# A change to a kernel

A Trainium2 kernel in raw Bass. Each change is traced through the code before it is run; then its result is given, and at the end why.

## The inputs

From the reference program:

~~~python
kernel_name = 'mk_gnn_ffn_d2_gnn_r16_ad7b88'
~~~

The reference program's inputs, by name, type and shape:

~~~text
x: float32 [6250, 256]
src: int32 [100000]
dst: int32 [100000]
edge_weight: float32 [100000]
L0_gnn_W: float32 [256, 256]
L0_gnn_bias: float32 [256]
L0_gnn_gamma: float32 [256]
L0_gnn_beta: float32 [256]
L0_ffn_attention_mask: float32 [8, 1, 1, 256]
L0_ffn_wr: float32 [256, 1]
L0_ffn_br: float32 [1]
L0_ffn_w1: float32 [256, 1024]
L0_ffn_b1: float32 [1024]
L0_ffn_w2: float32 [1024, 256]
L0_ffn_b2: float32 [256]
L1_gnn_W1: float32 [256, 256]
L1_gnn_b1: float32 [256]
L1_gnn_W2: float32 [256, 256]
L1_gnn_b2: float32 [256]
L1_gnn_eps: float32 [1]
L1_gnn_offset: float32 [256]
L1_gnn_scale: float32 [256]
L1_ffn_Wr: float32 [256, 8]
L1_ffn_br: float32 [8]
L1_ffn_ln_g: float32 [8, 256]
L1_ffn_ln_b: float32 [8, 256]
L1_ffn_W1: float32 [8, 256, 1024]
L1_ffn_b1: float32 [8, 1024]
L1_ffn_W2: float32 [8, 1024, 256]
L1_ffn_b2: float32 [8, 256]
~~~

## The kernel

This version passes the check below. Parts that the changes do not touch are left out, as marked.

~~~python
from contextlib import ExitStack, contextmanager
import concourse.bass as bass
from concourse import mybir
ALU = mybir.AluOpType
ACT = mybir.ActivationFunctionType
AX = mybir.AxisListType
F32 = mybir.dt.float32
I32 = mybir.dt.int32
U32 = mybir.dt.uint32
F32R = mybir.dt.float32r
BF16 = mybir.dt.bfloat16
P = 128
D = 256
KD = D // P
N = 6250
NT = -(-N // P)
NLAST = N - (NT - 1) * P
E = 100000
# ... lines 19 to 25 left out
RUN = 8
# ... lines 27 to 30 left out
CHUNKS = (E + NT * (P - 1 + RUN - 1)) // P
TRASH = P * CHUNKS
RECORDS = TRASH + RUNS_D * P * RUN
GB = 16
GSEM = 4
STEPS = CHUNKS // GB
BANK = 512
GROUP = 7
GROUPS = NT // GROUP
TOPK = max(1, int(0.5 * N)) - 1
NE = 8
# ... lines 42 to 44 left out
MTILES = (2 * NT * P + NE * (MT - 1)) // MT
SC = MTILES * MT // P
MIN_PAIRS = 2 * NT * P // (2 * MT)
# ... lines 48 to 53 stand in the diff
        self.engine, self.sem, self.base, self.n = engine, sem, 0, 0
    def __call__(self, instruction):
        self.n += 1
        instruction.then_inc(self.sem, 1)
        self.engine.wait_ge(self.sem, self.base + self.n)
    @contextmanager
    def loop(self, first, last, per):
        start = self.base + self.n
        with self.engine.Fori(first, last) as i:
            self.base, self.n = (i - first) * per + start, 0
            yield i
            assert self.n == per, self.n
        self.base, self.n = start + (last - first) * per, 0
def wait(engine, sem, value):
    if not (isinstance(value, int) and value <= 0):
        engine.wait_ge(sem, value)
def build(nc, x, src, dst, edge_weight, g0_w, g0_bias, g0_gamma, g0_beta, f0_wr, f0_br, f0_w1, f0_b1, f0_w2, f0_b2,
          g1_w1, g1_b1, g1_w2, g1_b2, g1_eps, g1_offset, g1_scale, m_wr, m_br, m_g, m_b, m_w1, m_b1, m_w2, m_b2, out):
    dram = lambda name, shape, dt=F32: nc.dram_tensor(name, shape, dt, kind="Internal").ap()
    table = [dram("table0", (NT * P, D)), dram("table1", (NT * P, D))]
# ... lines 74 to 80 stand in the diff
    ctx = ExitStack()
    with ctx:
        def sem(name):
            return ctx.enter_context(nc.semaphore(name))
        def sb(name, shape, dt=F32, at=None):
            return (at or ctx).enter_context(nc.sbuf_tensor(name, shape, dt))
        s = Steps(nc.vector, sem("vector_step"))
        dma_open = sem("indirect_dma_open")
        psum = ctx.enter_context(nc.psum_tensor("psum", [P, 8, BANK], F32))
        X = sb("X", [P, NT + 1, D])
        ident = sb("ident", [P, P])
        columns = sb("columns", [P, P])
        before = sb("before", [P, P])
        ones = sb("ones", [P, P])
# ... lines 95 to 102 stand in the diff
        tile_pairs = sb("tile_pairs", [P, 1], I32)
        node_of = sb("node_of", [P, SC], I32)
        home_of = sb("home_of", [P, SC], I32)
        share_of = sb("share_of", [P, SC])
        wgt = sb("wgt", [P, NT])
# ... lines 108 to 112 left out
        def row(of, t):
            return of[:, bass.ds(t, 1), :].rearrange("p a d -> p (a d)")
        def group_rows(of, g):
            return of[:, bass.ts(g, GROUP), :]
        def each_group(body):
            for g in range(GROUPS):
                body(g, g, g > 0)
# ... lines 120 to 126 left out
        def row_stats(dve, steps, rows):
            with steps.loop(0, GROUPS, 1) as g:
                for m in range(GROUP):
                    ins = dve.bn_stats(row(stats, g * GROUP + m), row(rows, g * GROUP + m))
                steps(ins)
            row_moments(dve, steps)
        def row_moments(dve, steps):
            mean, var = moments[:, :, 0], moments[:, :, 1]
# ... lines 135 to 140 left out
        var_ready, root_ready = sem("var_ready"), sem("root_ready")
        def row_rstd(dve, steps, eps, n):
            dve.tensor_scalar(rstd[:], moments[:, :, 1], eps, None, ALU.add).then_inc(var_ready, 1)
            dve.wait_ge(root_ready, n)
            steps(dve.reciprocal(rstd[:], rstd[:]))
        def row_root(act, n):
            act.wait_ge(var_ready, n)
            act.activation(rstd[:], rstd[:], ACT.Sqrt).then_inc(root_ready, 1)
# ... lines 149 to 152 left out
        with ExitStack() as scope, nc.Block() as block:
# ... lines 154 to 213 left out
            permuted, across_kept, turned, rec_kept = (sem(w) for w in ("permuted", "across_kept", "records_turned", "rec_kept"))
            scattered = [sem("scattered0"), sem("scattered1")]
            scale_ready, xn_ready = sem("x_scale_ready"), sem("xn_ready")
            stored = [sem(f"xn_stored{u}") for u in range(4)]
# ... lines 218 to 419 left out
            def _(act):
# ... lines 421 to 423 left out
                for g in range(NG):
# ... lines 425 to 435 left out
                    for t in tiles_in(g):
                        if t >= 4:
                            act.wait_ge(stored[t % 4], 16 * (t // 4))
                        act.activation(xn[:, t % 4, :], row(X, t), ACT.Identity, bias=minus_mean[:, t:t + 1],
                                       scale=rstd[:, t:t + 1]).then_inc(xn_ready, 1)
            @block.tensor
            def _(pe):
# ... lines 443 to 478 left out
                def turn(g):
                    pe.wait_ge(across_kept, g + 1)
                    if g >= 1:
                        pe.wait_ge(rec_kept, g)
                    pe.transpose(psum[:, 4, 0:2 * SLOT_C], across[:, g % 2, :], ident[0:2 * SLOT_C, 0:2 * SLOT_C]).then_inc(turned, 1)
# ... lines 484 to 515 left out
        with ExitStack() as scope, nc.Block() as block:
# ... lines 517 to 520 left out
            turned, ends_made, weights_made, fields_out = (sem(w) for w in ("fields_turned", "ends_made", "weights_made", "fields_out"))
# ... lines 522 to 535 left out
            def _(pe):
                for b in range(7):
# ... lines 538 to 543 left out
                    if b in (3, 6):
                        ins.then_inc(turned, 1)
            @block.vector
            def _(dve):
                for h, (lo, hi) in enumerate(HALVES):
                    dve.wait_ge(turned, h + 1)
# ... lines 550 to 557 left out
            def _(act):
                for h, (lo, hi) in enumerate(HALVES):
                    act.wait_ge(turned, h + 1)
                    act.copy(weight[:, lo:hi], psum[:, 2 + h, 0:hi - lo]).then_inc(weights_made, 1)
        class FinishedTile:
            def __init__(self, here, name):
                self.rows = here("rows", [P, D])
                self.staged, self.turned = sem(name + "staged"), sem(name + "tile_turned")
            def stage(self, act, k, t):
                wait(act, self.turned, k)
                act.copy(self.rows[:], row(A, t)).then_inc(self.staged, 1)
            def turn(self, pe, k, bank_free, times):
                wait(pe, bank_free, times)
                pe.wait_ge(self.staged, k + 1)
                for i in range(KD):
                    ins = pe.transpose(psum[:, 7, i * P:(i + 1) * P], self.rows[:, i * P:(i + 1) * P], ident[:])
                ins.then_inc(self.turned, 1)
        class NodeRows:
            def __init__(self, here):
# ... lines 577 to 579 left out
                self.loaded = sem("g0_w_in")
                self.xt_out, self.across, self.made, self.made_out = (sem("g0_" + w) for w in ("xt_out", "across", "made", "made_out"))
                self.counted = sem("g0_counted")
            def load(self, sp):
                sp.dma_start(self.w[:], g0_w.rearrange("(k p) n -> p k n", p=P)).then_inc(self.loaded, 16)
            def turn(self, pe, k):
                self.tile.turn(pe, k, self.made_out, k)
            def keep_turned(self, act, k):
                act.wait_ge(self.tile.turned, k + 1)
                act.copy(self.xt[:].rearrange("p k n -> p (k n)"), psum[:, 7, 0:D]).then_inc(self.xt_out, 1)
# ... lines 590 to 604 left out
            def count_nodes(self, dve, t, nodes):
                for i in range(KD):
                    ins = dve.bn_stats(node_stats[:, i, bass.ds(t, 1), :].rearrange("p a s -> p (a s)"),
                                       psum[:, 7, D + i * P:D + i * P + nodes])
                ins.then_inc(self.counted, 1)
            def keep_result(self, act, k, t):
                act.wait_ge(self.made, k + 1)
# ... lines 612 to 621 stand in the diff
                self.xt, self.hidden = here("xt", [P, KD, P]), here("hidden", [P, KD, P])
                self.result, self.centred = here("result", [P, D]), here("centred", [P, D])
                self.stat, self.mean_var, self.root = here("stat", [P, 6]), here("mean_var", [P, 2]), here("root", [P, 1])
                self.loaded = sem("g1_params")
                self.xt_out = sem("g1_xt_out")
                self.hid, self.hid_out, self.made, self.made_out = (sem("g1_" + w) for w in ("hid", "hid_out", "made", "made_out"))
                self.var_ready, self.root_ready = sem("g1_var"), sem("g1_root")
                self.step, self.stat_open = sem("g1_tile_step"), sem("g1_stat_open")
            def load(self, sp):
                sp.dma_start(self.w1[:], g1_w1.rearrange("(k p) n -> p k n", p=P)).then_inc(self.loaded, 16)
                sp.dma_start(self.w2[:], g1_w2.rearrange("(k p) n -> p k n", p=P)).then_inc(self.loaded, 16)
                sp.dma_start(self.b1[:], g1_b1).then_inc(self.loaded, 16)
# ... lines 634 to 639 stand in the diff
                act.wait_ge(self.tile.turned, k + 1)
                act.copy(self.xt[:].rearrange("p k n -> p (k n)"), psum[:, 7, 0:D]).then_inc(self.xt_out, 1)
# ... lines 642 to 661 left out
            def root_of(self, act, k):
                act.wait_ge(self.var_ready, k + 1)
                act.activation(self.root[:], self.root[:], ACT.Sqrt).then_inc(self.root_ready, 1)
            def steps_of(self, dve, k, done):
# ... lines 666 to 671 stand in the diff
                done(dve.bn_stats(self.stat[:], self.result[:]))
                dve.sem_inc(self.stat_open, 1)
                done(dve.bn_aggr(self.mean_var[:], self.stat[:]))
                done(dve.scalar_tensor_tensor(self.centred[:], self.result[:], self.mean_var[:, 0:1], self.scale[:],
                                              ALU.subtract, ALU.mult))
                dve.tensor_scalar(self.root[:], self.mean_var[:, 1:2], 1e-10, None, ALU.add).then_inc(self.var_ready, 1)
            def add(self, dve, k, t):
                done = self.steps_of(dve, k, 3)
# ... lines 680 to 685 stand in the diff
                    ins = dve.tensor_tensor(group_rows(X, g), group_rows(X, g), self.offset[:].unsqueeze(1).to_broadcast([P, GROUP, D]),
                                            ALU.add)
                s(ins)
        def order_finishes(dve):
            chunk_tile_n = chunk_tile[0:1, 0:CHUNKS].rearrange("a (n g) -> a n g", g=GB)[:, :, 0]
# ... lines 691 to 695 left out
            s(dve.scalar_tensor_tensor(complete[:], finished[:, 0:STEPS], -float(NT), complete[:], ALU.add, ALU.mult))
            s(dve.tensor_scalar(finish_tile[:, 0:STEPS], complete[:], float(NT), None, ALU.add))
            last = finished[:, STEPS:STEPS + 1]
            s(dve.tensor_scalar(last, last, float(NT - 1), None, ALU.min))
            s(dve.tensor_copy(finish_tile[:, STEPS:STEPS + 1], last))
# ... lines 701 to 707 stand in the diff
                here = lambda what, shape, dt=F32: sb(name + what, shape, dt, scope)
                got = here("got", [P, 2, GB, D])
                route = here("route", [P, 2, GB, P])
                added = sem(name + "added")
# ... lines 712 to 716 left out
                def tile_to_finish(n, engine):
                    return nc.values_load(finish_tile[0:1, n:n + 1], engines=(engine,), min_val=0, max_val=NT,
                                          skip_runtime_bounds_check_because="the order is clamped to the tiles")
                def left_over(engine, body):
                    first_left = engine.value_load(finish_tile[0:1, STEPS:STEPS + 1], min_val=0, max_val=NT - 1)
                    ahead = engine.value_load(finish_tile[0:1, STEPS + 1:STEPS + 2], min_val=FINISHES - (NT - 1), max_val=FINISHES)
                    with engine.Fori(first_left, NT) as t:
                        body(t + ahead, t)
                    return ahead + (NT - 1)
# ... lines 726 to 731 stand in the diff
                        u = n % 2
                        for g in range(GROUPS_OF):
                            if n >= 2:
                                pool.wait_ge(pairs_summed, ((n - 2) * GB + (g + 1) * GSEM) // 2)
                            pool.sem_inc(dma_open, 1)
# ... lines 737 to 742 left out
                def _(dve):
# ... lines 744 to 749 left out
                    def add_sums(n, g):
# ... lines 751 to 756 left out
                        for j in range(GSEM):
# ... lines 758 to 761 left out
                            dve.wait_ge(added, c + 1)
                            dve.tensor_tensor(to, to, sums_of(c), ALU.add).then_inc(added, 1)
# ... lines 764 to 770 left out
                    dve.engine_nop().then_inc(added, 1)
                    for n in range(STEPS):
                        for g in range(GROUPS_OF):
                            add_sums(n, g)
                            if not through_mlp and n >= 2 and g == 0:
                                tiles_of.count(dve, n - 2, tile_to_finish(n - 1, mybir.EngineType.DVE))
# ... lines 777 to 790 stand in the diff
                        last = left_over(dve, lambda k, t: tiles_of.count(dve, k, t))
                        dve.wait_ge(tiles_of.made_out, last + 1)
                        tiles_of.count_nodes(dve, NT - 1, NLAST)
                @block.tensor
                def _(pe):
                    pe.wait_ge(tiles_of.loaded, tiles_of.LOADS * 16 if through_mlp else 16)
                    for n in range(STEPS):
                        u = n % 2
                        for g in range(GROUPS_OF):
                            pe.wait_ge(routed, n * GROUPS_OF + g + 1)
                            pe.wait_ge(gathered[u][g], (uses + n // 2 + 1) * (16 * GSEM))
                            for j in range(g * GSEM, (g + 1) * GSEM):
                                c = n * GB + j
                                if c % 2 == 0 and c >= 2 * BANKS:
                                    pe.wait_ge(added, c - 2 * BANKS + 3)
                                ins = pe.matmul(sums_of(c), route[:, u, j, :], got[:, u, j, :], start=True, stop=True)
                                if c % 2 == 1:
# ... lines 808 to 823 stand in the diff
                            tiles_of.turn(pe, k)
                            tiles_of.first_product(pe, k)
                            tiles_of.second_product(pe, k)
                        left_over(pe, products)
                @block.scalar
                def _(act):
                    if through_mlp:
                        act.wait_ge(tiles_of.loaded, tiles_of.LOADS * 16)
                    for n in range(1, STEPS):
                        act.wait_ge(added, n * GB + 1)
                        t = tile_to_finish(n, mybir.EngineType.Activation)
                        tiles_of.tile.stage(act, n - 1, t)
# ... lines 836 to 862 stand in the diff
                            tiles_of.keep_result(act, k, t)
                        tiles_of.keep_result(act, FINISHES - 1, previous)
                        left_over(act, finish)
        aggregate(table[0], "g0_", False, source, local, weight)
        field_scope.close()
        class Turn:
            def __init__(self, name, scope, groups=2):
                self.ring = sb(name + "ring", [P, groups, GROUP, D], at=scope)
                self.ready, self.turned, self.out = sem(name + "ring_ready"), sem(name + "turned"), sem(name + "turned_out")
            def normalise(self, dve, g, u):
                for m in range(GROUP):
                    ins = normalise_tile(dve, self.ring[:, u, m, :], X, g * GROUP + m)
                ins.then_inc(self.ready, 1)
            def turn(self, pe, g, u, m, again):
                if m == 0:
                    pe.wait_ge(self.ready, g + 1)
                if again:
                    pe.wait_ge(self.out, g * GROUP + (m + 1 - GROUP))
                for k in range(KD):
                    ins = pe.transpose(psum[:, m, k * P:(k + 1) * P], self.ring[:, u, m, k * P:(k + 1) * P], ident[:])
                ins.then_inc(self.turned, 1)
        class TokenWeights:
            def __init__(self, scope):
# ... lines 886 to 892 left out
                self.loaded, self.high, self.low = sem("f0_weights"), sem("f0_weights_hi"), sem("f0_weights_lo")
            def load(self, sp):
                sp.dma_start(self.ht[:].rearrange("p (k n) -> p k n", k=KD), f0_w1.rearrange("(k p) n -> p k n", p=P)).then_inc(self.loaded, 16)
                sp.dma_start(self.w2[:].rearrange("p (k n) -> p k n", k=HB), f0_w2.rearrange("(k p) n -> p k n", p=P)).then_inc(self.loaded, 16)
                sp.dma_start(self.b1[:], f0_b1).then_inc(self.loaded, 16)
                sp.dma_start(self.b2[:], f0_b2.rearrange("(a n) -> a n", a=1)).then_inc(self.loaded, 16)
            def split_high(self, act):
                act.wait_ge(self.loaded, 64)
                act.copy(self.w1_hi[:], self.ht[:]).then_inc(self.high, 1)
                act.copy(self.w2_hi[:], self.w2[:]).then_inc(self.high, 1)
                act.copy(self.b2_hi[:], self.b2[:]).then_inc(self.high, 1)
                act.copy(self.ones_r[:], ones[0:1, :]).then_inc(self.high, 1)
            def split_low(self, pool):
                pool.wait_ge(self.high, 4)
                pool.tensor_tensor(self.w1_lo[:], self.ht[:], self.w1_hi[:], ALU.subtract).then_inc(self.low, 1)
                pool.tensor_tensor(self.w2_lo[:], self.w2[:], self.w2_hi[:], ALU.subtract).then_inc(self.low, 1)
                pool.tensor_tensor(self.b2_lo[:], self.b2[:], self.b2_hi[:], ALU.subtract).then_inc(self.low, 1)
# ... lines 910 to 913 left out
        with ExitStack() as scope, nc.Block() as block:
# ... lines 915 to 919 left out
            wr = here("wr", [P, D])
            scored = here("scored", [P, GROUP, D])
            turn = Turn("ln1_", scope)
            params = sem("bn_params")
# ... lines 924 to 926 left out
            def _(sp):
                for to, of in ((gamma, g0_gamma), (beta, g0_beta), (bias, g0_bias)):
                    sp.dma_start(to[:], of).then_inc(params, 16)
                sp.dma_start(wr[:], f0_wr.partition_broadcast(P)).then_inc(params, 16)
                sp.dma_start(f0_br_row[:], f0_br.partition_broadcast(P)).then_inc(params, 16)
                token.load(sp)
                sp.wait_ge(params, 80)
            @block.scalar
            def _(act):
                act.wait_ge(var_ready, 2)
                act.activation(root[:], root[:], ACT.Sqrt).then_inc(root_ready, 1)
                token.split_high(act)
                row_root(act, 3)
                def turn_out(g, u, again):
                    for m in range(GROUP):
                        act.wait_ge(turn.turned, g * GROUP + (m + 1))
                        act.copy(AT[:, :, bass.ds((g * GROUP + m) * P, P)], psum[:, m, 0:D].rearrange("p (k n) -> p k n", k=KD)
                                 ).then_inc(turn.out, 1)
                over_groups(act, turn_out)
            @block.gpsimd
            def _(pool):
                token.split_low(pool)
                def residual(g, u, again):
                    pool.wait_ge(turn.ready, g + 1)
                    pool.tensor_tensor(group_rows(X, g), group_rows(X, g), turn.ring[:, u, :, :], ALU.add).then_inc(ring_used, 1)
                over_groups(pool, residual)
            @block.tensor
            def _(pe):
# ... lines 955 to 960 left out
                pe.wait_ge(params, 80)
                over_groups(pe, lambda g, u, again: [turn.turn(pe, g, u, m, u or again) for m in range(GROUP)])
            @block.vector
            def _(dve):
# ... lines 965 to 967 left out
                dve.wait_ge(params, 80)
                dve.tensor_scalar(root[:], node_moments[:, :, 1], 1e-5, None, ALU.add).then_inc(var_ready, 1)
                s(dve.tensor_tensor(shift[:], node_moments[:, :, 0], bias[:], ALU.add))
                s(dve.tensor_tensor(shift[:], bias[:], shift[:], ALU.subtract))
                dve.wait_ge(root_ready, 2)
# ... lines 973 to 992 left out
                def normalise(g, u, again):
                    if again:
                        dve.wait_ge(turn.turned, g * GROUP - GROUP)
                        dve.wait_ge(ring_used, g - 1)
                    turn.normalise(dve, g, u)
                    dve.wait_ge(turn.ready, g + 1)
                    dve.tensor_tensor(scored[:], turn.ring[:, u, :, :], wr[:].unsqueeze(1).to_broadcast([P, GROUP, D]),
                                      ALU.mult).then_inc(score_step, 1)
                    dve.wait_ge(score_step, 2 * g + 1)
                    dve.tensor_reduce(wgt[:, bass.ts(g, GROUP)], scored[:], AX.X, ALU.add).then_inc(score_step, 1)
                    dve.wait_ge(score_step, 2 * g + 2)
                over_groups(dve, normalise)
                s(dve.tensor_scalar(wgt[:], wgt[:], f0_br_row[:, 0:1], None, ALU.add))
        class TopK:
            STEPS = 36
# ... lines 1008 to 1077 left out
        with ExitStack() as scope, nc.Block() as block:
# ... lines 1079 to 1111 left out
            def _(pe):
                def work(n, searching, part):
                    if part(1):
                        m, u = part(1)
                        pe.wait_ge(x_ready, m + 1)
                        for b in range(HB):
                            wait(pe, hid_out, m * HB + (b - 3))
# ... lines 1119 to 1125 left out
                    if part(0):
                        m, u = part(0)
                        pe.wait_ge(h_split, (m + 1) * 4)
                        for j in range(2):
                            wait(pe, made_out, 2 * m + (j - 1))
# ... lines 1131 to 1139 left out
            def _(act):
                def work(n, searching, part):
                    if part(2):
                        m, u = part(2)
                        wait(act, hid, HB * (m - 1))
                        act.copy(xt_hi[:, u, :, :], AT[:, :, bass.ts(m, MT)]).then_inc(x_hi_ready, 1)
                    if part(1):
                        m, u = part(1)
                        wait(act, made, 2 * (m - 1))
                        for q in range(4):
                            wait(act, h_split, 4 * (m - 1) + (q + 1))
# ... lines 1151 to 1156 left out
                            act.copy(ht_hi[:, u, of], ht[:, of]).then_inc(h_hi, 1)
# ... lines 1158 to 1166 left out
            def _(pool):
                def work(n, searching, part):
                    if part(2):
                        m, u = part(2)
                        pool.wait_ge(x_hi_ready, m + 1)
                        pool.tensor_tensor(xt_lo[:, u, :, :], AT[:, :, bass.ts(m, MT)], xt_hi[:, u, :, :],
                                           ALU.subtract).then_inc(x_ready, 1)
                    if part(1):
                        m, u = part(1)
                        for q in range(4):
                            of = slice(q * QUARTER, (q + 1) * QUARTER)
                            pool.wait_ge(h_hi, 4 * m + (q + 1))
                            pool.tensor_tensor(ht_lo[:, u, of], ht[:, of], ht_hi[:, u, of], ALU.subtract).then_inc(h_split, 1)
# ... lines 1180 to 1197 left out
        with ExitStack() as scope, nc.Block() as block:
# ... lines 1199 to 1201 left out
            stored = sem("t1_stored")
            turn = Turn("t1_", scope, GROUPS)
            table_rows = table[1].rearrange("(t p) d -> p t d", p=P)
            @block.sync
            def _(sp):
# ... lines 1207 to 1209 left out
                def store(g, u, again):
                    sp.wait_ge(turn.ready, g + 1)
                    sp.dma_start(table_rows[:, bass.ts(g, GROUP), :], turn.ring[:, u, :, :]).then_inc(stored, 16)
                each_group(store)
                sp.wait_ge(stored, 16 * GROUPS)
# ... lines 1215 to 1217 left out
            def _(act):
                row_root(act, 4)
                act.wait_ge(eps_ready, 1)
                def keep_own(g, u, again):
                    act.wait_ge(turn.ready, g + 1)
# ... lines 1223 to 1225 left out
            def _(dve):
# ... lines 1227 to 1229 left out
                each_group(lambda g, u, again: turn.normalise(dve, g, u))
        aggregate(table[1], "g1_", True, source, local, weight)
        field_scope.close()
        graph.close()
# ... lines 1234 to 1242 stand in the diff
            pick = here("pick", [P, NT])
            expo, total = here("expo", [P, NT, NE]), here("total", [P, NT])
            prob = here("prob", [P, NT, 2])
            sums = here("sums", [P, NE, C + 1])
# ... lines 1247 to 1256 left out
            node, node2 = here("node", [P, NT]), here("node2", [P, C])
            is_lo = here("is_lo", [P, 2, 2 * GROUP, P])
# ... lines 1259 to 1267 stand in the diff
            map_ready, map_out, map_in = sem("r_map_ready"), sem("r_map_out"), sem("r_map_in")
            is_hi_ready, hots_ready, fields_ready = sem("r_is_hi_ready"), sem("r_hots_ready"), sem("r_fields_ready")
# ... lines 1270 to 1287 stand in the diff
                sp.wait_ge(map_out, 16)
                sp.dma_start(expert[:], expert_row.rearrange("(a p) -> a p", a=1)).then_inc(map_in, 16)
# ... lines 1290 to 1305 stand in the diff
                act.activation(prob[:].rearrange("p t e -> p (t e)"), top[:].rearrange("p t e -> p (t e)"),
                               ACT.Exp).then_inc(exp_done, 1)
                def fill_fields(g, u, again):
# ... lines 1309 to 1311 left out
                    for c in range(2 * GROUP):
                        at_c = g * (2 * GROUP) + c
                        ins = act.activation(fields[:, u, c, 1, :], is_hi[:, u, c, :], ACT.Copy, scale=share[:, at_c:at_c + 1])
                    ins.then_inc(fields_ready, 1)
                for g in range(GROUPS):
# ... lines 1317 to 1335 stand in the diff
                    part_of = flat[:, h * NT * NE:(h + 1) * NT * NE]
                    pe.matmul(psum[:, 3 + h, 0:NT * NE], before[:], part_of, start=True, stop=True).then_inc(ranked, 1)
                    pe.matmul(psum[:, 5 + h, 0:NT * NE], ones[:], part_of, start=True, stop=True).then_inc(ranked, 1)
                def place(g, u, again):
# ... lines 1340 to 1345 left out
                pe.matmul(psum[:, 0, 0:2 * SC], zero_row[:, 0:P], zero_row[:], start=True, stop=False)
                over_groups(pe, place)
# ... lines 1348 to 1362 stand in the diff
                s(dve.memset(zero_row[:], 0.0))
                s(dve.tensor_scalar(node[:], columns[:, 0:NT], float(P), part[:, 0:1], ALU.mult, ALU.add))
                s(dve.tensor_scalar(node2[:].rearrange("p (t k) -> p t k", k=2), node[:].unsqueeze(2).to_broadcast([P, NT, 2]),
# ... lines 1366 to 1377 stand in the diff
                    s(dve.scalar_tensor_tensor(work2[:], work2[:], -float(NE), numbers, ALU.mult, ALU.add))
                    s(dve.tensor_reduce(pick[:], work2[:], AX.X, ALU.min))
                    s(dve.tensor_scalar(pick[:], pick[:], float(NE), None, ALU.add))
                    s(dve.tensor_tensor(hot[:, :, k, :], numbers, wide(pick[:]), ALU.is_equal))
# ... lines 1382 to 1387 left out
                dve.tensor_tensor(top[:], top[:], pick[:].unsqueeze(2).to_broadcast([P, NT, 2]), ALU.subtract).then_inc(exp_ask, 1)
# ... lines 1389 to 1435 left out
                dve.tensor_scalar(exp_i[:], exp_f[:], float(NE - 1), None, ALU.min).then_inc(map_ready, 1)
# ... lines 1437 to 1439 left out
                dve.wait_ge(placed, GROUPS + 1)
# ... lines 1441 to 1446 left out
        with ExitStack() as scope, nc.Block() as block:
            here = lambda what, shape, dt=F32: sb("e_" + what, shape, dt, scope)
            def loaded_and_low(what, shape):
                loaded = here(what, shape)
# ... lines 1451 to 1466 left out
            params = sem("e_params")
# ... lines 1468 to 1470 left out
            turned, x_ready = sem("e_turned"), sem("e_x_ready")
# ... lines 1472 to 1474 left out
            added = [sem("e_added0"), sem("e_added1")]
# ... lines 1476 to 1498 left out
            def _(sp):
                def work(part):
                    if part(3):
                        m, u = part(3)
                        one = expert_of(sp, m)
                        wait(sp, hid, HB * (m - 1))
# ... lines 1505 to 1699 left out
~~~

## The check

Each version is built for the chip and then run in the instruction-level simulator with its race detector on. The run must end, and the outputs must be finite and agree with the reference within bounds. A version can fail by a data race, a semaphore race, a deadlock, NaN or inf, wrong values, a read of memory that it has not written, or a refusal by the build. The simulator fills memory that was never written with NaN and refuses most reads of bytes that still belong to an earlier tile.

## Change 1, to the kernel above

~~~diff
--- before.py
+++ after.py
@@ -48,6 +48,7 @@
 PEELED = 4
 assert MIN_PAIRS > PEELED and (MTILES - 2 * MIN_PAIRS) * MT % (2 * P) == 0
 assert EP * EJ == E and NG * GC == EJ and RUNS_D * RUN * P < BIG and CHUNKS % GB == 0 and NT % GROUP == 0 and GROUPS % 2 == 1
+LN_EPS = 1e-5
 assert RUN == 8 and P == 128 and RUNS_D <= 4 and NG <= P and NG % EG == 0 and NT <= TP == 2 * TB and NBLK <= 7 and BLK <= P
 class Steps:
     def __init__(self, engine, sem):
@@ -74,7 +75,7 @@
     records = dram("records", (2 * RECORDS,))
     kept_fields = [dram("edge_source", (P, CHUNKS), I32), dram("edge_local", (P, CHUNKS)), dram("edge_weights", (P, CHUNKS))]
     chunk_tile_row = dram("chunk_tile_row", (7 * P,), I32)
-    expert_table = dram("expert_table", (NT * P, D))
+    expert_table = dram("expert_table", ((NT + 1) * P, D))
     combined = dram("combined", ((NT + 2) * P, D))
     expert_row = dram("expert_row", (P,), I32)
     by_node = lambda a: a[0:(NT - 1) * P, :].rearrange("(t p) d -> p t d", p=P)
@@ -95,8 +96,10 @@
         ones_last = sb("ones_last", [P, P])
         part = sb("part", [P, 1])
         chunk_tile = sb("chunk_tile", [1, 7 * P], I32)
-        stats = sb("stats", [P, NT, 6])
-        moments = sb("moments", [P, NT, 2])
+        row_numbers = sb("row_numbers", [P, (NT + 1) * NE])
+        stats = row_numbers[:, 0:NT * 6].rearrange("p (t s) -> p t s", s=6)
+        moments = row_numbers[:, NT * 6:NT * 8].rearrange("p (t s) -> p t s", s=2)
+        scores = row_numbers[:].rearrange("p (t e) -> p t e", e=NE)
         rstd = sb("rstd", [P, NT])
         mw = sb("mw", [P, NT])
         expert = sb("expert", [1, P], I32)
@@ -612,10 +615,21 @@
                 act.sem_inc(dma_open, 1)
                 act.copy(row(A, t), psum[:, 7, 0:D]).then_inc(self.made_out, 1)
         class GraphTiles:
-            LOADS = 6
+            LOADS = 7
             PER_TILE = 5
+            PER_LN = 3
+            BANK_OF = 6
             def __init__(self, here):
                 self.tile = FinishedTile(here, "g1_")
+                self.wr = here("wr", [P, KD, NE])
+                self.normal, self.normal_t = here("normal", [P, D]), here("normal_t", [P, D])
+                self.ln_stat, self.ln_moments = here("ln_stat", [P, 6]), here("ln_moments", [P, 2])
+                self.ln_root, self.ln_inverse, self.ln_scale = here("ln_root", [P, 2]), here("ln_inverse", [P, 2]), here("ln_scale", [P, 1])
+                self.ln_var, self.ln_root_ready = sem("g1_ln_var"), sem("g1_ln_root")
+                self.ln_step = sem("g1_ln_step")
+                self.normal_ready, self.landed, self.stored = sem("g1_normal"), sem("g1_normal_landed"), sem("g1_normal_stored")
+                self.normal_turned, self.normal_out = sem("g1_normal_turned"), sem("g1_normal_out")
+                self.scored, self.scores_kept = sem("g1_scored"), sem("g1_scores_kept")
                 self.w1, self.w2 = here("w1", [P, KD, D]), here("w2", [P, KD, D])
                 self.b1, self.b2 = here("b1", [P, KD]), here("b2", [1, D])
                 self.offset, self.scale = here("offset", [P, D]), here("scale", [P, D])
@@ -634,6 +648,7 @@
                 sp.dma_start(self.b2[:], g1_b2.rearrange("(a n) -> a n", a=1)).then_inc(self.loaded, 16)
                 sp.dma_start(self.offset[:], g1_offset.partition_broadcast(P)).then_inc(self.loaded, 16)
                 sp.dma_start(self.scale[:], g1_scale.partition_broadcast(P)).then_inc(self.loaded, 16)
+                sp.dma_start(self.wr[:], m_wr.rearrange("(k p) n -> p k n", p=P)).then_inc(self.loaded, 16)
             def turn(self, pe, k):
                 self.tile.turn(pe, k, self.made_out, k)
             def keep_turned(self, act, k):
@@ -666,6 +681,10 @@
                 steps = Steps(dve, self.step)
                 steps.base = k * self.PER_TILE + done
                 return steps
+            def ln_steps_of(self, dve, k, done):
+                steps = Steps(dve, self.ln_step)
+                steps.base = k * self.PER_LN + done
+                return steps
             def centre(self, dve, k):
                 done = self.steps_of(dve, k, 0)
                 dve.wait_ge(self.made_out, k + 1)
@@ -680,6 +699,56 @@
                 dve.wait_ge(self.root_ready, k + 1)
                 done(dve.reciprocal(self.root[:], self.root[:]))
                 done(dve.scalar_tensor_tensor(row(X, t), self.centred[:], self.root[:, 0:1], row(X, t), ALU.mult, ALU.add))
+            def take_stats(self, dve, k, t):
+                done = self.ln_steps_of(dve, k, 0)
+                dve.sem_inc(self.stat_open, 1)
+                done(dve.bn_stats(self.ln_stat[:], row(X, t)))
+                dve.sem_inc(self.stat_open, 1)
+                done(dve.bn_aggr(self.ln_moments[:], self.ln_stat[:]))
+                var = self.ln_moments[:, 1:2]
+                dve.tensor_scalar(self.ln_root[:, 0:1], var, 1.0 + LN_EPS, LN_EPS * LN_EPS, ALU.mult, ALU.add)
+                dve.tensor_scalar(self.ln_root[:, 1:2], var, LN_EPS, None, ALU.add).then_inc(self.ln_var, 1)
+            def ln_root_of(self, act, k):
+                act.wait_ge(self.ln_var, k + 1)
+                act.activation(self.ln_root[:], self.ln_root[:], ACT.Sqrt).then_inc(self.ln_root_ready, 1)
+            def normalise(self, dve, k, t):
+                done = self.ln_steps_of(dve, k, 2)
+                dve.wait_ge(self.ln_root_ready, k + 1)
+                done(dve.reciprocal(self.ln_inverse[:], self.ln_root[:]))
+                wait(dve, self.scores_kept, k)
+                dve.tensor_tensor(self.ln_scale[:], self.ln_root[:, 0:1], self.ln_inverse[:, 1:2], ALU.mult)
+                wait(dve, self.stored, k)
+                wait(dve, self.normal_turned, k)
+                dve.tensor_scalar(self.normal[:], row(X, t), self.ln_moments[:, 0:1], self.ln_inverse[:, 0:1],
+                                  ALU.subtract, ALU.mult).then_inc(self.normal_ready, 1)
+            def store_normal(self, sp, k, t):
+                sp.wait_ge(self.normal_ready, k + 1)
+                sp.dma_start(expert_table.rearrange("(t p) d -> p t d", p=P)[:, bass.ds(t, 1), :],
+                             self.normal[:].rearrange("p (a d) -> p a d", a=1)).then_inc(self.landed, 16)
+                sp.wait_ge(self.landed, 16 * k + 16)
+                sp.sem_inc(self.stored, 1)
+            def turn_normal(self, pe, k):
+                pe.wait_ge(self.normal_ready, k + 1)
+                wait(pe, self.normal_out, k)
+                for i in range(KD):
+                    ins = pe.transpose(psum[:, self.BANK_OF, i * P:(i + 1) * P], self.normal[:, i * P:(i + 1) * P], ident[:])
+                ins.then_inc(self.normal_turned, 1)
+            def keep_normal_turned(self, act, k):
+                act.wait_ge(self.normal_turned, k + 1)
+                wait(act, self.scored, k)
+                act.copy(self.normal_t[:], psum[:, self.BANK_OF, 0:D]).then_inc(self.normal_out, 1)
+            def score(self, pe, k):
+                pe.wait_ge(self.normal_out, k + 1)
+                wait(pe, self.scores_kept, k)
+                for i in range(KD):
+                    ins = pe.matmul(psum[:, self.BANK_OF, D:D + NE], self.normal_t[:, i * P:(i + 1) * P], self.wr[:, i, :],
+                                    start=i == 0, stop=i == KD - 1)
+                ins.then_inc(self.scored, 1)
+            def keep_scores(self, act, k, t):
+                act.wait_ge(self.scored, k + 1)
+                act.sem_inc(dma_open, 1)
+                act.activation(row(scores, t), psum[:, self.BANK_OF, D:D + NE], ACT.Copy,
+                               scale=self.ln_scale[:, 0:1]).then_inc(self.scores_kept, 1)
             def add_offset(self, dve):
                 dve.wait_ge(self.loaded, self.LOADS * 16)
                 for g in range(GROUPS):
@@ -701,7 +770,7 @@
             s(dve.tensor_scalar(finish_tile[:, STEPS + 1:STEPS + 2], last, -1.0, float(STEPS - 1), ALU.mult, ALU.add))
         gathered = [[sem(f"gathered{u}{g}") for g in range(GB // GSEM)] for u in range(2)]
         def aggregate(rows, name, through_mlp, source, local, weight):
-            BANKS = 7
+            BANKS = 6 if through_mlp else 7
             GROUPS_OF = GB // GSEM
             FINISHES = STEPS - 1
             with ExitStack() as scope, nc.Block() as block:
@@ -726,6 +795,10 @@
                 @block.sync
                 def _(sp):
                     tiles_of.load(sp)
+                    if through_mlp:
+                        for k in range(FINISHES):
+                            tiles_of.store_normal(sp, k, tile_to_finish(k + 1, mybir.EngineType.SP))
+                        left_over(sp, lambda k, t: tiles_of.store_normal(sp, k, t))
                 @block.gpsimd
                 def _(pool):
                     for n in range(STEPS):
@@ -777,14 +850,26 @@
                             if through_mlp and n >= 2 and g == 1:
                                 tiles_of.centre(dve, n - 2)
                             if through_mlp and n >= 3 and g == 0:
-                                tiles_of.add(dve, n - 3, tile_to_finish(n - 2, mybir.EngineType.DVE))
+                                t = tile_to_finish(n - 2, mybir.EngineType.DVE)
+                                tiles_of.add(dve, n - 3, t)
+                                tiles_of.take_stats(dve, n - 3, t)
+                            if through_mlp and n >= 3 and g == 1:
+                                tiles_of.normalise(dve, n - 3, t)
                     if through_mlp:
-                        tiles_of.add(dve, FINISHES - 2, tile_to_finish(STEPS - 2, mybir.EngineType.DVE))
+                        t = tile_to_finish(STEPS - 2, mybir.EngineType.DVE)
+                        tiles_of.add(dve, FINISHES - 2, t)
                         tiles_of.centre(dve, FINISHES - 1)
-                        tiles_of.add(dve, FINISHES - 1, tile_to_finish(STEPS - 1, mybir.EngineType.DVE))
+                        tiles_of.take_stats(dve, FINISHES - 2, t)
+                        tiles_of.normalise(dve, FINISHES - 2, t)
+                        t = tile_to_finish(STEPS - 1, mybir.EngineType.DVE)
+                        tiles_of.add(dve, FINISHES - 1, t)
+                        tiles_of.take_stats(dve, FINISHES - 1, t)
+                        tiles_of.normalise(dve, FINISHES - 1, t)
                         def finish(k, t):
                             tiles_of.centre(dve, k)
                             tiles_of.add(dve, k, t)
+                            tiles_of.take_stats(dve, k, t)
+                            tiles_of.normalise(dve, k, t)
                         left_over(dve, finish)
                     else:
                         tiles_of.count(dve, FINISHES - 1, tile_to_finish(STEPS - 1, mybir.EngineType.DVE))
@@ -808,16 +893,26 @@
                                     ins.then_inc(pairs_summed, 1)
                             if n >= 2 and g == (0 if through_mlp else 1):
                                 tiles_of.second_product(pe, n - 2)
+                            if through_mlp and n >= 4 and g == 0:
+                                tiles_of.score(pe, n - 4)
                             if n >= 1 and g == (1 if through_mlp else 2):
                                 tiles_of.turn(pe, n - 1)
                             if n >= 1 and g == 3:
                                 tiles_of.first_product(pe, n - 1)
+                            if through_mlp and n >= 3 and g == 3:
+                                tiles_of.turn_normal(pe, n - 3)
                     tiles_of.second_product(pe, FINISHES - 1)
                     if through_mlp:
+                        tiles_of.score(pe, FINISHES - 3)
+                        for k in (FINISHES - 2, FINISHES - 1):
+                            tiles_of.turn_normal(pe, k)
+                            tiles_of.score(pe, k)
                         def products(k, t):
                             tiles_of.turn(pe, k)
                             tiles_of.first_product(pe, k)
                             tiles_of.second_product(pe, k)
+                            tiles_of.turn_normal(pe, k)
+                            tiles_of.score(pe, k)
                         left_over(pe, products)
                     else:
                         def products(k, t):
@@ -836,27 +931,42 @@
                         if through_mlp:
                             if n >= 2:
                                 tiles_of.keep_result(act, n - 2)
+                            if n >= 4:
+                                tiles_of.keep_scores(act, n - 4, tile_to_finish(n - 3, mybir.EngineType.Activation))
+                            if n >= 3:
+                                tiles_of.ln_root_of(act, n - 3)
                             tiles_of.keep_turned(act, n - 1)
                             if n >= 2:
                                 tiles_of.root_of(act, n - 2)
                             tiles_of.hide(act, n - 1)
+                            if n >= 3:
+                                tiles_of.keep_normal_turned(act, n - 3)
                         else:
                             if n >= 2:
                                 tiles_of.keep_result(act, n - 2, previous)
                             tiles_of.keep_turned(act, n - 1)
                         previous = t
-                    act.wait_ge(added, CHUNKS + 1)
                     if through_mlp:
                         tiles_of.keep_result(act, FINISHES - 1)
+                        tiles_of.keep_scores(act, FINISHES - 3, tile_to_finish(FINISHES - 2, mybir.EngineType.Activation))
                         tiles_of.root_of(act, FINISHES - 1)
+                        for k in (FINISHES - 2, FINISHES - 1):
+                            tiles_of.ln_root_of(act, k)
+                            tiles_of.keep_normal_turned(act, k)
+                            tiles_of.keep_scores(act, k, tile_to_finish(k + 1, mybir.EngineType.Activation))
+                        act.wait_ge(added, CHUNKS + 1)
                         def finish(k, t):
                             tiles_of.tile.stage(act, k, t)
                             tiles_of.keep_turned(act, k)
                             tiles_of.hide(act, k)
                             tiles_of.keep_result(act, k)
                             tiles_of.root_of(act, k)
+                            tiles_of.ln_root_of(act, k)
+                            tiles_of.keep_normal_turned(act, k)
+                            tiles_of.keep_scores(act, k, t)
                         left_over(act, finish)
                     else:
+                        act.wait_ge(added, CHUNKS + 1)
                         def finish(k, t):
                             tiles_of.tile.stage(act, k, t)
                             tiles_of.keep_turned(act, k)
@@ -1234,9 +1344,7 @@
         with ExitStack() as scope, nc.Block() as block:
             here = lambda what, shape, dt=F32: sb("r_" + what, shape, dt, scope)
             C = 2 * NT
-            wr, br = here("wr", [P, KD, NE]), here("br", [P, NE])
-            xr = here("xr", [P, GROUP, D])
-            root2 = here("root2", [P, NT])
+            br = here("br", [P, NE])
             logit, work, work2 = here("logit", [P, NT, NE]), here("work", [P, NT, NE]), here("work2", [P, NT, NE])
             hot = here("hot", [P, NT, 2, NE])
             top = here("top", [P, NT, 2])
@@ -1259,9 +1367,7 @@
             is_hi = here("is_hi", [P, 2, 2 * GROUP, SC])
             fields = here("fields", [P, 2, 2 * GROUP, 2, SC])
             pad, past_end = here("pad", [P, SC]), here("past_end", [P, 2])
-            turn = Turn("r_", scope, GROUPS)
             params = sem("r_params")
-            scored = sem("r_scored")
             kept = sem("r_kept")
             exp_ask, exp_done = sem("r_exp_ask"), sem("r_exp_done")
             hot_ready, ranked = sem("r_hot"), sem("r_ranked")
@@ -1270,18 +1376,12 @@
             placed = sem("r_placed")
             @block.sync
             def _(sp):
-                sp.dma_start(wr[:], m_wr.rearrange("(k p) n -> p k n", p=P)).then_inc(params, 16)
                 sp.dma_start(br[:], m_br.partition_broadcast(P)).then_inc(params, 16)
-                table_rows = expert_table.rearrange("(t p) d -> p t d", p=P)
-                def keep_rows(g, u, again):
-                    sp.wait_ge(turn.ready, g + 1)
-                    sp.dma_start(table_rows[:, bass.ts(g, GROUP), :], turn.ring[:, u, :, :]).then_inc(kept, 16)
-                each_group(keep_rows)
                 homes = combined.rearrange("(t p) d -> p t d", p=P)
                 sp.dma_start(homes[:, 0:NT + 1, :], X[:]).then_inc(kept, 16)
                 sp.dma_start(homes[:, NT + 1:NT + 2, :], X[:, NT:NT + 1, :]).then_inc(kept, 16)
-                sp.wait_ge(kept, 16 * GROUPS + 32)
-                sp.wait_ge(params, 32)
+                sp.wait_ge(kept, 32)
+                sp.wait_ge(params, 16)
                 sp.wait_ge(map_ready, 1)
                 sp.dma_start(expert_row.rearrange("(p a) -> p a", a=1), exp_i[:],
                              allow_slow_non_contiguous=True).then_inc(map_out, 16)
@@ -1290,16 +1390,6 @@
                 sp.wait_ge(map_in, 16)
             @block.scalar
             def _(act):
-                row_root(act, 5)
-                act.wait_ge(var_ready, 6)
-                act.activation(root2[:], root2[:], ACT.Sqrt).then_inc(root_ready, 1)
-                def turn_out(g, u, again):
-                    for m in range(GROUP):
-                        act.wait_ge(turn.turned, g * GROUP + (m + 1))
-                        if again or u:
-                            act.wait_ge(scored, g * GROUP + (m + 1 - GROUP))
-                        act.copy(xr[:, m, :], psum[:, m, 0:D]).then_inc(turn.out, 1)
-                each_group(turn_out)
                 act.wait_ge(exp_ask, 1)
                 act.activation(expo[:].rearrange("p t e -> p (t e)"), work[:].rearrange("p t e -> p (t e)"),
                                ACT.Exp).then_inc(exp_done, 1)
@@ -1317,19 +1407,6 @@
                     fill_fields(g, g % 2, g >= 2)
             @block.tensor
             def _(pe):
-                pe.wait_ge(params, 32)
-                def score(g, m):
-                    pe.wait_ge(turn.out, g * GROUP + (m + 1))
-                    for k in range(KD):
-                        ins = pe.matmul(psum[:, 7, (g * GROUP + m) * NE:(g * GROUP + m + 1) * NE], xr[:, m, k * P:(k + 1) * P],
-                                        wr[:, k, :], start=k == 0, stop=k == KD - 1)
-                    ins.then_inc(scored, 1)
-                for g in range(-1, GROUPS):
-                    for m in range(GROUP):
-                        if g + 1 < GROUPS:
-                            turn.turn(pe, g + 1, g + 1, m, g >= 0)
-                        if g >= 0:
-                            score(g, m)
                 pe.wait_ge(hot_ready, 1)
                 flat = hot[:].rearrange("p t k e -> p (t k e)")
                 for h in range(2):
@@ -1348,15 +1425,6 @@
                 pe.matmul(psum[:, 0, 0:2 * SC], zero_row[:, 0:P], zero_row[:], start=False, stop=True).then_inc(placed, 1)
             @block.vector
             def _(dve):
-                row_stats(dve, s, X)
-                row_rstd(dve, s, 1e-5, 5)
-                s(dve.tensor_tensor(root2[:], moments[:, :, 1], rstd[:], ALU.mult))
-                s(dve.tensor_tensor(root2[:], root2[:], rstd[:], ALU.mult))
-                dve.tensor_scalar(root2[:], root2[:], 1e-5, None, ALU.add).then_inc(var_ready, 1)
-                dve.wait_ge(root_ready, 6)
-                s(dve.reciprocal(pick[:], root2[:]))
-                s(dve.tensor_tensor(rstd[:], rstd[:], pick[:], ALU.mult))
-                each_group(lambda g, u, again: turn.normalise(dve, g, u))
                 s(dve.memset(keep[:], 1.0))
                 s(dve.memset(keep[:, :, 0:1], 0.0))
                 s(dve.memset(sums[:, :, 0:1], 0.0))
@@ -1366,12 +1434,10 @@
                                     1.0, None, ALU.add))
                 for j in range(2):
                     s(dve.tensor_scalar(past_end[:, j:j + 1], part[:], float((NT + j) * P + 1), None, ALU.add))
-                dve.wait_ge(params, 32)
-                dve.wait_ge(scored, NT)
+                dve.wait_ge(params, 16)
                 numbers = columns[:, 0:NE].unsqueeze(1).to_broadcast([P, NT, NE])
                 wide = lambda a: a.unsqueeze(2).to_broadcast([P, NT, NE])
-                s(dve.tensor_tensor(logit[:], psum[:, 7, 0:NT * NE].rearrange("p (t e) -> p t e", e=NE), wide(root2[:]), ALU.mult))
-                s(dve.tensor_tensor(logit[:], logit[:], br[:].unsqueeze(1).to_broadcast([P, NT, NE]), ALU.add))
+                s(dve.tensor_tensor(logit[:], scores[:, 0:NT, :], br[:].unsqueeze(1).to_broadcast([P, NT, NE]), ALU.add))
                 def best(k, scores):
                     s(dve.tensor_reduce(top[:, :, k], scores[:], AX.X, ALU.max))
                     s(dve.tensor_tensor(work2[:], scores[:], wide(top[:, :, k]), ALU.is_equal))
~~~

### Trace

1. Hunks in order.
   - `LN_EPS` is added.
   - `expert_table` grows by P rows.
   - `stats` and `moments` become views of `row_numbers`, [P, 400] fp32, and `scores` views the same bytes.
   - `GraphTiles` gains `wr`, `normal`, `normal_t`, small columns, ten semaphores, PSUM bank 6, and `LOADS` 7.
   - New methods are `ln_steps_of`, `take_stats`, `ln_root_of`, `normalise`, `store_normal`, `turn_normal`, `keep_normal_turned`, `score` and `keep_scores`.
   - `BANKS` becomes 6 for the MLP pass.
   - SP, DVE, PE and ACT loops call the new methods, and the ACT wait on `added` moves later.
   - The router block loses statistics, turning, scoring and table stores, and reads `scores`.

2. Arithmetic. The old router had rstd = 1/sqrt(v+e), root2 = sqrt(v·rstd²+e), and a row scale of rstd/root2. Since root2² = (v(1+e)+e²)/(v+e), the new `ln_root` columns are r0 = sqrt(v(1+e)+e²) and r1 = sqrt(v+e). Then rstd/root2 = 1/r0, which is `ln_inverse[:, 0:1]`, and root2 = r0/r1, which is `ln_scale`. The formulas agree, and `keep_scores` multiplies by root2 as the removed DVE line did. A zero variance gives r0 = 1e-5, so no division by zero.

3. Bounds and trips. NT = 49, CHUNKS = 106566 // 128 = 832, STEPS = 52, FINISHES = 51. `tile_to_finish` can give 49. `row(scores, 49)` needs 50 rows, and 400/8 = 50. The DRAM view has 50 tiles, and X has 50. X row 49 was already read by `homes[:, 0:NT + 1, :]` and updated by `add`, so it is defined before the new reads.

4. Does `scores` overwrite live statistics? `stats` takes columns 0..293 and `moments` 294..391. Their printed users before the pass are the earlier blocks, whose last is the t1 normalisation. The router's users are removed. The MLP pass uses its own `ln_stat` and `ln_moments`. Every tile is finished once or left over, so rows 0..48 are written before the router reads `scores[:, 0:NT, :]`. Later unseen lines are not judged.

5. Tile indices. `stage(n-1)` uses finish n, so item k uses finish k+1. `add(n-3)` uses n-2, `keep_scores(n-4)` uses n-3, and SP uses k+1: all consistent. The last loop trip n = 51 reaches add 48, `turn_normal` 48, score 47. Tails give add 49 and 50, score 48, then turn and score 49 and 50. No item is skipped or repeated.

6. Counts. `take_stats` takes two `ln_step` steps and `normalise` one from base 3k+2, matching `PER_LN = 3`. Loads are w1, w2, b1, b2, offset, scale, wr: seven, so 112.

7. Can PE write bank 6 while ACT reads it? `score(k)` waits `normal_out` k+1, after ACT's copy of the turned rows. `turn_normal(k+1)` waits `normal_ready` k+2, and DVE reaches that increment only past `wait(dve, self.scores_kept, k)` for item k+1, which is count k+1. So ACT has finished `keep_scores(k)`. Chunk sums occupied the first `BANKS` banks with bank 7 for tiles; six leaves bank 6 free, and the reuse wait `added, c - 2 * BANKS + 3` scales: at c = 12 it wants 3, the nop plus chunks 0 and 1. The definition of `sums_of` is left out. The Trainium skill's PSUM page says to guard by bank and quadrant; these waits do so.

8. SBUF reuse. `normal` is overwritten only after `stored` k and `normal_turned` k. `normal_t` waits `scored` k. `ln_scale` waits `scores_kept` k. ACT reads `ln_scale` after `scored`, reached through `normal_ready`, whose increment sits on a later DVE instruction than the `ln_scale` write. Is an unsignalled predecessor finished by then? The PSUM page of the Trainium skill calls the VectorE queue strict FIFO, and the later instruction follows it in the same pipeline; the two `ln_root` columns rest on that too. `ln_inverse` is waited by its step before use.

9. DRAM. `store_normal` waits `landed` at 16k+16 before the next store, so repeated writes to row 49 are ordered and no two DMAs share the count. `stored` has one incrementer.

10. Deadlock, trip n. PE g0 `score(n-4)` needs `keep_normal_turned(n-4)` at the end of ACT trip n-1, which needs PE g3 of n-1. ACT trip n then does `keep_result(n-2)`, `keep_scores(n-4)`, `ln_root_of(n-3)`; the last needs `take_stats` at DVE g0. DVE g1 `normalise(n-3)` follows. PE g3 `turn_normal(n-3)` needs that, and its last matmul pair needs `added` 16n+5, which is DVE g0 complete. ACT ends with `keep_normal_turned(n-3)`. No edge points back. At n = 3 score is absent, and `turn_normal(0)` is first.

11. Tail. DVE runs add 49, centre 50, stats 49, normalise 49. ACT runs result 50, scores 48, root 50, then LN root 49: root 50 needs centre 50, which stands before normalise 49. PE runs second product 50, score 48, turn 49. Does `added` moving lose a guard? It precedes the left-over `stage`, the next read of A, so it is kept where A is read. In `left_over` all engines use the order centre, add, stats, normalise, turn, score.

12. Operand rules. The transposes and matmuls are fp32 into one bank; the two score matmuls are adjacent with `start=i == 0`. ACT reads PSUM with a [P, 1] scale, a form `fill_fields` already uses. GpSimd touches no PSUM. Growth is about 2.2 KiB per partition in the pass; the full SBUF and semaphore totals cannot be formed.

13. Router removals. `params` drops to one load, 16. `kept` to two, 32. The `var_ready` and `root_ready` values 5 and 6 disappear on both sides. PE still begins with `hot_ready`. Stores of `expert_table` have landed within the earlier pass.

14. Weighing. No fault is found. The riskiest access is PE's next `turn_normal` into bank 6 beside ACT's score read, closed indirectly by `wait(dve, self.scores_kept, k)`. Residual risk lies in unseen users of `moments` or `rstd`, and space. A pass is the forecast.

Verdict before the run: it passes the check (chance of passing: 82 in 100).

### Result

The version passed the check.

## Why change 1 passed

A near version deadlocked:

~~~text
DeadlockException: Deadlock detected!
simulate(): machine quiescent with 13 timeline(s) still parked — deadlock:
  Core 0: DVE waits for an instruction of its own.
  The program has branches, so an instruction said to be still to come may never run.
  Core 0: DVE is stuck at I-28354 (EventSemaphore, just before kernel.py:687): g1_tile_step (Sem214) is 8 and must be >= 9. DVE I-28355 (BNStatsAggregate, kernel.py:687) would add 1, but comes 1 instruction after this wait, on the same engine; 407 more instructions would add to it.
[cut]
~~~

From that version to this one:

~~~diff
--- before.py
+++ after.py
@@ -617,5 +617,6 @@
         class GraphTiles:
             LOADS = 7
-            PER_TILE = 8
+            PER_TILE = 5
+            PER_LN = 3
             BANK_OF = 6
             def __init__(self, here):
@@ -626,4 +627,5 @@
                 self.ln_root, self.ln_inverse, self.ln_scale = here("ln_root", [P, 2]), here("ln_inverse", [P, 2]), here("ln_scale", [P, 1])
                 self.ln_var, self.ln_root_ready = sem("g1_ln_var"), sem("g1_ln_root")
+                self.ln_step = sem("g1_ln_step")
                 self.normal_ready, self.landed, self.stored = sem("g1_normal"), sem("g1_normal_landed"), sem("g1_normal_stored")
                 self.normal_turned, self.normal_out = sem("g1_normal_turned"), sem("g1_normal_out")
@@ -680,4 +682,8 @@
                 steps.base = k * self.PER_TILE + done
                 return steps
+            def ln_steps_of(self, dve, k, done):
+                steps = Steps(dve, self.ln_step)
+                steps.base = k * self.PER_LN + done
+                return steps
             def centre(self, dve, k):
                 done = self.steps_of(dve, k, 0)
@@ -695,5 +701,6 @@
                 done(dve.scalar_tensor_tensor(row(X, t), self.centred[:], self.root[:, 0:1], row(X, t), ALU.mult, ALU.add))
             def take_stats(self, dve, k, t):
-                done = self.steps_of(dve, k, 5)
+                done = self.ln_steps_of(dve, k, 0)
+                dve.sem_inc(self.stat_open, 1)
                 done(dve.bn_stats(self.ln_stat[:], row(X, t)))
                 dve.sem_inc(self.stat_open, 1)
@@ -706,5 +713,5 @@
                 act.activation(self.ln_root[:], self.ln_root[:], ACT.Sqrt).then_inc(self.ln_root_ready, 1)
             def normalise(self, dve, k, t):
-                done = self.steps_of(dve, k, 7)
+                done = self.ln_steps_of(dve, k, 2)
                 dve.wait_ge(self.ln_root_ready, k + 1)
                 done(dve.reciprocal(self.ln_inverse[:], self.ln_root[:]))
~~~

The riskiest place is the DVE step count. `Steps` waits for `self.base + self.n`, so a fixed base such as `k * self.PER_TILE + done` is right only if the steps sharing a semaphore are issued in that numbering. DVE issues `centre(dve, n - 2)` before `normalise(dve, n - 3, t)` in the same g == 1 turn, so tile k+1 starts before tile k is normalised.

In the near version all eight steps of a tile shared `g1_tile_step`. By n = 3, `centre(0)`, `add(0)` and `take_stats(0)` had given 3 + 2 + 2 = 7. `centre(1)` has base 8: its `bn_stats` raises the count to 8, and its wait wants 9. The missing increment belongs to the reciprocal in `normalise(0)`, issued later on DVE. The message fits: 8, must be >= 9, and the aggregate comes next on the same engine.

Here `done = self.ln_steps_of(dve, k, 2)` counts the normalising steps on `ln_step`. `g1_tile_step` sees only centre and add: 3 + 2 = 5 before `centre(1)`, its base. `ln_step` sees 2 + 1 = 3 before `take_stats(1)`, also its base. The added `dve.sem_inc(self.stat_open, 1)` raises another semaphore and changes neither count. The tail keeps both orders: add 49, centre 50, take_stats 49, normalise 49, add 50. The rule comes from the code, and the message confirms it.

The trace in hindsight. The forecast was right. Step 6 came closest, but only compared totals: "matching `PER_LN = 3`". It never asked whether centre k+1 runs between a tile's statistics and its normalising, which is what decides the case. Steps 10 and 11 list the DVE order without tying it to the step bases.

Step 12 is false once. "About 2.2 KiB" is, by tensor sizes alone, 64 + 1024 + 1024 + 24 + 8 + 8 + 8 + 4 = 2164 bytes in `GraphTiles`, plus 32 for `row_numbers` (1600 bytes in place of 1176 + 392): 2196 bytes. "A form `fill_fields` already uses" holds for the scale only: `fill_fields` reads `is_hi`, an SBUF tensor, not PSUM. Step 13's "PE still begins with `hot_ready`" is also wrong in its "still": PE's router work used to begin with `pe.wait_ge(params, 32)` and the scoring, and begins with `hot_ready` only now.

The pass settles step 14's doubt on space; for the simulator, but not for the chip, it also settles the doubt on unseen users of `moments` and step 8's reliance on an unsignalled DVE predecessor.

To carry over. When software-pipelined work on one engine counts steps on a semaphore from fixed per-tile bases, list the issue order across neighbouring tiles and check that all earlier numbers are issued before each base is used; matching totals per tile is not enough.
